# A change to a kernel

A Trainium2 kernel in Tile. Each change is traced through the code before it is run; then its result is given, and at the end why.

## The inputs

From the reference program:

~~~python
kernel_name = 'mk_gnn_preln_d1_gnn_r8_8262ed'
_drawn_inputs = setup_inputs
def setup_inputs(seed: int=0):
    np.random.seed(seed)
    _w = jnp.asarray
    def _rec_inputs():
        import jax
        import jax.numpy as jnp
        _gk = jax.random.key(seed)
        x = -0.0002117 + 1 * jax.random.normal(jax.random.fold_in(_gk, 1), (6250, 512), jnp.float32)
        src = jax.random.randint(jax.random.fold_in(_gk, 2), (100000,), 0, 6250, jnp.int32)
        dst = jax.random.randint(jax.random.fold_in(_gk, 3), (100000,), 0, 6250, jnp.int32)
        _o = jnp.argsort(dst, stable=True)
        src = src[_o]
        dst = dst[_o]
        return (x, src, dst)
    x, src, dst = _rec_inputs()
    def _L0_gnn_setup():
        import jax, jax.numpy as jnp
        import numpy as np
        N = 6250
        E = 20000
        D = 512
        H = 512
        NEG_SLOPE = 0.01
        def _cheb_norm(src, dst, n):
            deg = jax.ops.segment_sum(jnp.ones((src.shape[0],), jnp.float32), src, num_segments=n)
            dinv = jnp.where(deg > 0, jax.lax.rsqrt(jnp.maximum(deg, 1.0)), 0.0)
            return -dinv[src] * dinv[dst]
        def _cheb_conv(x, src, dst, norm, W0, W1, b):
            def prop(h):
                return jax.ops.segment_sum(h[src] * norm[:, None], dst, num_segments=x.shape[0])
            out = x @ W0
            tx1 = prop(x)
            out = out + tx1 @ W1
            return out + b
        def _layer_norm(x, gamma, beta, eps=1e-05):
            mu = jnp.mean(x, axis=-1, keepdims=True)
            var = jnp.mean(jnp.square(x - mu), axis=-1, keepdims=True)
            return (x - mu) * jax.lax.rsqrt(var + eps) * gamma + beta
        key = jax.random.key(seed)
        ks = jax.random.split(key, 8)
        s_in = 1.0 / np.sqrt(D)
        s_h = 1.0 / np.sqrt(H)
        x = jax.random.normal(ks[0], (N, D), jnp.float32)
        edge_index = jax.random.randint(ks[1], (2, E), 0, N, dtype=jnp.int64)
        return {'x': x, 'W1_0': jax.random.normal(ks[2], (D, H), jnp.float32) * s_in, 'W1_1': jax.random.normal(ks[3], (D, H), jnp.float32) * s_in, 'b1': jnp.zeros((H,), jnp.float32), 'gamma': jnp.ones((H,), jnp.float32), 'beta': jnp.zeros((H,), jnp.float32), 'W2_0': jax.random.normal(ks[4], (H, H), jnp.float32) * s_h, 'W2_1': jax.random.normal(ks[5], (H, H), jnp.float32) * s_h, 'b2': jnp.zeros((H,), jnp.float32), 'edge_index': edge_index}
    _L0_gnn_all = _L0_gnn_setup()
    _L0_gnn_in = {k: v for k, v in _L0_gnn_all.items() if k in ('W1_0', 'W1_1', 'b1', 'gamma', 'beta', 'W2_0', 'W2_1', 'b2')}
    del _L0_gnn_all
    return {'x': x, 'src': src, 'dst': dst, 'L0_gnn_W1_0': _L0_gnn_in['W1_0'], 'L0_gnn_W1_1': _L0_gnn_in['W1_1'], 'L0_gnn_b1': _L0_gnn_in['b1'], 'L0_gnn_gamma': _L0_gnn_in['gamma'], 'L0_gnn_beta': _L0_gnn_in['beta'], 'L0_gnn_W2_0': _L0_gnn_in['W2_0'], 'L0_gnn_W2_1': _L0_gnn_in['W2_1'], 'L0_gnn_b2': _L0_gnn_in['b2']}
def setup_inputs(seed=0):
    import zlib
    import numpy as np
    out = dict(_drawn_inputs(seed))
    spreads = {'L0_gnn_b1': (0.0, 0.1),
     'L0_gnn_gamma': (1.0, 0.2),
     'L0_gnn_beta': (0.0, 0.1),
     'L0_gnn_b2': (0.0, 0.1)}
    factors = {}
    for name, (base, spread) in spreads.items():
        noise = np.random.default_rng([zlib.crc32(name.encode()), seed]).standard_normal(out[name].shape)
        drawn = base * np.exp(spread * noise) if base else spread * noise
        out[name] = jnp.asarray(drawn.astype(out[name].dtype))
    for name, factor in factors.items():
        out[name] = (out[name] * factor).astype(out[name].dtype)
    return out
~~~

## The kernel

This version passes the check below. Parts that the changes do not touch are left out, as marked.

~~~python
import math
from contextlib import ExitStack
from itertools import zip_longest
import concourse.bass as bass
import concourse.tile as tile
from concourse import mybir
from concourse._compat import with_exitstack
F32 = mybir.dt.float32
BF = mybir.dt.bfloat16
I32 = mybir.dt.int32
U8 = mybir.dt.uint8
AF = mybir.ActivationFunctionType
OP = mybir.AluOpType
# ... lines 14 to 18 left out
P = 128
# ... lines 20 to 23 left out
Q = 32
NQ = P // Q
STEP = 3
DRIFT = 32
RE = 14
RAW = 76
PAD = 16
LATE = 3
AHEAD_OF = 27
JOIN = 12
FIRST = 4
# ... lines 35 to 40 stand in the diff
    slots, prev, last = list(range(lent)), [-1] * lent, {}
    size = most
    while len(slots) < 2 * chunks:
        for k in range(size):
# ... lines 45 to 54 stand in the diff
    KD = D // P
    for lo in range(0, P, Q):
        of = bass.AP(tensor=w.tensor, offset=w.offset + (lo // Q) * P * D, ap=[[D, Q], [Q * D, KD], [1, D]])
        nc.sync.dma_start(t[lo : lo + Q], of)
@with_exitstack
def gnn_kernel(
    ctx: ExitStack,
# ... lines 62 to 74 left out
):
    nc = tc.nc
    N, D = x.shape
    E = src.shape[0]
    NB = -(-N // P)
# ... lines 80 to 82 left out
    KD = D // P
    NC = -(-E // P)
    NG = -(-NC // P)
    TAIL = E % P
    NU = -(-NC // STEP)
    NS = -(-NU // NQ)
    unit = [max(0, NU - NQ * (NS - g)) for g in range(NS + 1)]
    rows = [min(P, N - i * P) for i in range(NB)]
    LAST = 18
    W = D + PAD
    const = ctx.enter_context(tc.tile_pool(name="const", bufs=1))
    dram = ctx.enter_context(tc.tile_pool(name="dram", bufs=1, space=bass.MemoryType.DRAM))
    def dup(ap, n):
        return bass.AP(tensor=ap.tensor, offset=ap.offset, ap=[[0, n], [1, ap.shape[0]]])
    tab = [dram.tile([n, w], F32, name=f"tab{i}") for i, (n, w) in enumerate(((NB * P, W), (N + 1, D)))]
    zero_row = (NB - LATE) * P
    assert N < NB * P
    ident = const.tile([P, P], F32, name="ident")
    iota_r = const.tile([P, P], F32, name="iota_r")
    ones = const.tile([P, 1], F32, name="ones")
    eps = const.tile([P, 1], F32, name="eps")
    root_eps = const.tile([P, 1], F32, name="root_eps")
    dinv = const.tile([P, NB], F32, name="dinv")
    ndinv = const.tile([P, NB], F32, name="ndinv")
    sdinv = const.tile([P, NB], F32, name="sdinv")
    root = const.tile([P, NB], F32, name="root")
    ln = const.tile([P, 2, NB], F32, name="ln")
    dlx = const.tile([P, 1 + STEP * NQ * NS + 1], F32, name="dlx")
    first = const.tile([P, NQ * NS + 1], F32, name="first")
    node_of = const.tile([P, NS], F32, name="node_of")
    minus = const.tile([P, 1], F32, name="minus")
# ... lines 114 to 118 left out
    sidx = const.tile([P, NC], I32, name="sidx")
    w_sb = [const.tile([P, KD, D], F32, name=f"w{i}") for i in range(2)]
# ... lines 121 to 124 left out
    quads = const.tile([P, 4 * P], BF, name="quads")
    src_hi = const.tile([P, RAW], F32, name="src_hi")
    p_id = const.tile([P, 1], F32, name="p_id")
    stay = ExitStack()
    places = stay.enter_context(tc.tile_pool(name="places", bufs=1)).tile([P, RE + NB, W], F32, name="places")
    w_at = NB - 2 * KD
    R = RE + w_at
# ... lines 132 to 140 stand in the diff
    src_i = ep.tile([EP, EJ], I32, name="src_i")
    diff = ep.tile([P, P], F32, name="diff")
    FG = NC // P - (E % (P * P) == 0)
    chunks = [ep.tile([P, NG, P], I32, name=name) for name in ("src_c", "dst_c")]
    def load_chunks(t, ids, lo, hi):
        nc.sync.dma_start(t[:, lo:hi, :], ids[lo * P * P : hi * P * P].rearrange("(g c e) -> c g e", c=P, e=P))
# ... lines 147 to 165 left out
    def load_x(i0, n):
        t = places[:, RE + i0 : RE + i0 + n, :D]
        full = sum(r == P for r in rows[i0 : i0 + n])
        if full:
            nc.sync.dma_start(t[:, :full, :],
                              x[i0 * P : (i0 + full) * P, :].rearrange("(i p) d -> p i d", p=P))
        for lo, hi in parts(rows[i0 + n - 1]) if full < n else ():
            at = (i0 + full) * P
            nc.sync.dma_start(t[lo:hi, full, :], x[at + lo : at + hi, :])
# ... lines 175 to 209 left out
    nc.gpsimd.iota(iota_r, pattern=[[1, P]], base=0, channel_multiplier=0,
                   allow_small_or_imprecise_dtypes=True)
# ... lines 212 to 223 left out
    with tc.tile_pool(name="turn_ps", bufs=1, space=bass.MemoryType.PSUM) as wps:
        with tc.issue_after(made.ins), tc.issue_after(rooted.ins):
            copied, turned = turn_src(wps, f, 0, 1)
    raw, issued, begun = FIRST, 0, []
    def gather_raw(after=None):
        nonlocal issued
        while issued < min(raw, X + RE + NB):
# ... lines 231 to 238 left out
            if after is not None:
                tc.add_manual_dep(got.ins, after.ins.name,
# ... lines 241 to 245 left out
    def open_to(t, after=None):
# ... lines 247 to 279 left out
    def turn_rest(wps):
        turn_src(wps, chunks[0].bitcast(F32)[:, 1:], 1, NG)
    def turn_dst(wps):
        with tc.issue_after(copied.ins):
            low = ep.tile([P, P], I32, name="low")
            nc.vector.tensor_single_scalar(low, chunks[0][:, 0, :], P - 1, op=OP.bitwise_and)
            nc.vector.tensor_copy(src_lo, low)
            nc.vector.tensor_copy(pick[:, :QUADS], ident[:, :QUADS])
            nc.vector.memset(dlx[:, 0:1], 0.0)
            nc.vector.memset(dlx[:, 1 + NC :], float(N))
        turned = chunks[1].bitcast(F32)
        nc.vector.tensor_scalar_add(turned, chunks[1], 1.0)
        dl_ps = wps.tile([P, NG * P], F32, name="dl_ps")
        for g in range(NG):
# ... lines 294 to 300 stand in the diff
        for q in range(NQ):
            for g, n in ((0, 1), (1, NS - 1)):
                at = STEP * (unit[g] + q)
                nc.tensor.matmul(row_ps[q * Q : (q + 1) * Q, g : g + n], last.to_broadcast([P, Q]),
                                 dlx[:, at : at + STEP * NQ * (n - 1) + 1 : STEP * NQ], start=True, stop=True)
        p_i = ep.tile([P, 1], I32, name="p_i")
        p_j = ep.tile([P, 1], F32, name="p_j")
        nc.vector.tensor_copy(p_i, p_id)
        nc.vector.tensor_single_scalar(p_i, p_i, Q - 1, op=OP.bitwise_and)
        nc.vector.tensor_copy(p_j, p_i)
        nc.vector.tensor_scalar(node_of, row_ps, p_j, None, op0=OP.add)
        nc.vector.tensor_scalar_mul(minus, last, -1.0)
        high = ep.tile([P, RAW], I32, name="high")
        nc.vector.tensor_single_scalar(high, sidx[:, :RAW], 7, op=OP.arith_shift_right)
        nc.vector.tensor_copy(src_hi, high)
    some = [*groups[:6], (groups[6][0], NB - LAST - groups[6][0])]
# ... lines 317 to 322 left out
    both = ep.tile([P, NB, 2, 2], F32, name="both")
    with tc.tile_pool(name="deg", bufs=1) as dp, tc.tile_pool(name="onehot", bufs=2) as ohp, tc.tile_pool(
        name="deg_ps", bufs=1, space=bass.MemoryType.PSUM
    ) as dps:
# ... lines 327 to 339 left out
        for g in range(EJ // (2 * GJ)):
# ... lines 341 to 362 left out
            if g in (1, 2):
                with tc.tile_pool(name="turn_ps", bufs=3 - g, space=bass.MemoryType.PSUM) as wps:
# ... lines 365 to 371 left out
    with tc.tile_pool(name="fold", bufs=1) as dp, tc.tile_pool(
        name="fold_ps", bufs=1, space=bass.MemoryType.PSUM
    ) as dps:
# ... lines 375 to 380 left out
        some = dp.tile([P, NB], F32, name="some")
        nc.vector.tensor_scalar_max(root, deg, 1.0)
        nc.scalar.activation(root, root, AF.Sqrt)
        nc.vector.tensor_single_scalar(some, deg, 0.0, op=OP.is_gt)
# ... lines 385 to 387 left out
    for i0, n in others:
# ... lines 389 to 397 left out
        nc.vector.tensor_copy(places[:, RE + i0 : RE + i0 + n, D : D + 1], dinv[:, cols, None])
        make_table(i0, n)
    early = NB - LAST
    nc.sync.dma_start(tab[0][: early * P, D : D + 1].rearrange("(i p) o -> p i o", p=P), dinv[:, :early, None])
    nc.vector.tensor_mul(sc[:, 0, :], rs_all, dinv)
    nc.vector.tensor_mul(sc[:, 1, :], nb_all, dinv)
    edges.close()
    unseen = const.tile([1, 1], I32, name="unseen")
    n_unseen = usual_path(tc, locals())
    stay.close()
    with tc.If(n_unseen > 0):
        general_path(tc, x, src, dst, bias1, bias2, gam, bet, w_sb, (W1_1, W1_0), (W2_1, W2_0), dinv, ndinv, ident, iota_r,
# ... lines 410 to 423 stand in the diff
    UN = STEP * P * N / E
    mean = [UN * u for u in unit[:NS]] + [N]
    drift = [0] + [DRIFT] * (NS - 2) + [min(DRIFT, int(mean[NS - 1]) - (NB - 1) * P - 1), 0]
    assert drift[NS - 1] >= Q // 2
    inside = []
    for i, r in enumerate(rows):
        some = [g for g in range(NS) if mean[g] - drift[g] <= i * P + r and mean[g + 1] + drift[g + 1] > i * P]
        inside.append(range(some[0], some[-1] + 1))
    with ExitStack() as es:
        pool = es.enter_context(tc.tile_pool(name="main", bufs=2))
        psum = es.enter_context(tc.tile_pool(name="main_ps", bufs=2, space=bass.MemoryType.PSUM))
        es.enter_context(tc.manual_schedule(engines={PE, POOL, SP}))
        is_lo, found, looked, gathered, ahead = [], 0, 0, X + places.shape[1], 0
        behind, behind_rows, summed, members = {}, {}, {}, []
        own_h, own_x, agg, placed, started, pre, late, theres = {}, {}, {}, {}, {}, {}, {}, {}
        SHIFTED = D - D % P
        lidx = pool.tile([P, NC - SHIFTED], I32, name="lidx", bufs=1)
        eidx = pool.tile([P, AHEAD_OF], I32, name="eidx", bufs=1)
# ... lines 442 to 454 stand in the diff
            k = layer * NC + t
            return lent[k] if k < X else places[:, slot(k), :D]
        def gather_to(layer, summed_to):
            nonlocal gathered
            t = gathered
            while t < NC and prev[layer * NC + t] < layer * NC + summed_to:
                own_scale = layer == 0 and t >= RAW
                nc.gpsimd.indirect_dma_start(
                    out=places[:, slot(t), :] if own_scale else zr(layer, t), out_offset=None,
                    in_=x if layer == 0 and t < RAW else tab[layer],
                    in_offset=bass.IndirectOffsetOnAxis(
                        ap=lidx[:, t - SHIFTED : t - SHIFTED + 1] if layer and t >= SHIFTED else sidx[:, t : t + 1], axis=0))
# ... lines 467 to 486 left out
        def find(tag):
# ... lines 488 to 494 left out
            is_lo.append(pool.tile([P, D], F32, name="xt").rearrange("p (j e) -> p j e", j=4))
            nc.vector.tensor_scalar(is_lo[-1], ps, p_id, None, op0=OP.is_equal)
            found += 4
        def look_up(tag):
# ... lines 499 to 501 left out
            at_lo = psum.tile([P, 4, P], F32, name=tag)
            at = looked
            assert at + 4 <= gathered
            where = is_lo.pop(0)
            for j in range(4):
                nc.tensor.matmul(at_lo[:, j, : 2 * NB], where[:, j, :], sc.rearrange("p k b -> p (k b)"),
                                 start=True, stop=True)
            is_hi = pool.tile([P, D], F32, name="t")[:, : 4 * NB].rearrange("p (j b) -> p j b", j=4)
            nc.vector.tensor_tensor(is_hi, src_hi[:, at : at + 4, None].to_broadcast([P, 4, NB]),
                                    iota_r[:, None, :NB].to_broadcast([P, 4, NB]), op=OP.is_equal)
            both = pool.tile([P, D], F32, name="h", bufs=HELD)[:, : 8 * NB].rearrange("p (j k b) -> p j k b", j=4, k=2)
            nc.vector.tensor_tensor(both, at_lo[:, :, : 2 * NB].rearrange("p j (k b) -> p j k b", k=2),
                                    is_hi[:, :, None, :].to_broadcast([P, 4, 2, NB]), op=OP.mult)
            ac = pool.tile([P, 4, 2], F32, name="ac", bufs=4)
            nc.vector.tensor_reduce(ac, both, AX.X, OP.add)
            for j in range(4):
                nc.scalar.activation(zr(0, at + j), zr(0, at + j), AF.Relu, bias=ac[:, j, 1:2], scale=ac[:, j, 0:1])
            looked += 4
        def load_h(layer, i, to):
            own_h[i] = to
            of, r = tab[layer], rows[i]
            pitch = of.shape[1]
            start = of.offset + (i * P + (layer == 1 and i >= NB - LATE)) * pitch
            if r < P:
                nc.vector.memset(to, 0.0)
            for k, n, m in ((0, r // Q, Q), (r // Q, 1, r % Q)):
                for lo in range(0, P if n * m else 0, Q):
                    at = start + k * Q * pitch + (lo // Q) * P
# ... lines 530 to 542 stand in the diff
            for lo, hi in parts(rows[i]):
                nc.sync.dma_start(own_x[i][lo:hi], x[i * P + lo : i * P + hi, :])
        def products(u_ps, hT, w, r, start, stop, some=range(KD)):
            for kc in some:
                nc.tensor.matmul(u_ps[:r], hT[:, kc, :r], w[:, kc, :], start=(start and kc == 0),
                                 stop=(stop and kc == KD - 1))
        def load_early(layer, i):
            if i > min(EARLY):
                load_h(layer, i, pool.tile([P, D], F32, name="pre", bufs=len(EARLY) - 1))
            else:
                load_h(layer, i, lent[0] if layer else pool.tile([P, D], F32, name="xt"))
            if layer == 0 and i >= NB - LATE:
# ... lines 555 to 563 stand in the diff
            if layer == 0:
                nc.vector.tensor_add(pre[i][:r], u_ps[:r], bias1[:r])
            else:
                nc.vector.scalar_tensor_tensor(u_ps[:r], u_ps[:r], root[:r, i : i + 1], bias2[:r], op0=OP.mult, op1=OP.add)
# ... lines 568 to 575 stand in the diff
            same = sum(len(c) == STEP for c in chunk)
            for q, k in ((0, same), (same, n - same)):
                assert k < 2 or len(chunk[q]) == len(chunk[q + k - 1])
                if k > 0:
# ... lines 580 to 587 stand in the diff
            if not some:
                return None
            ps = psum.tile([P, LATE, P], F32, name="hT_ps")
            ones_of = sel.bitcast(BF).rearrange("p q s (e w) -> p q s e w", w=2)
            for q in some:
                t, n = chunk[q][0], len(chunk[q])
                for bs in (range(2), range(2, LATE)):
                    w = len(bs)
                    hot = pool.tile([P, D], F32, name="t").bitcast(BF)[:, : n * w * P].rearrange(
                        "p (k b e) -> p k b e", k=n, b=w)
                    nc.vector.tensor_tensor(hot, e_src[:, t : t + n, bs[0] : bs[-1] + 1, None].to_broadcast([P, n, w, P]),
                                            iota_r[:, None, None, :].to_broadcast([P, n, w, P]), op=OP.is_equal)
                    for b in bs:
                        for k in range(n):
                            nc.tensor.matmul(ps[:, b, q * Q : (q + 1) * Q], hot[:, k, b - bs[0], :], ones_of[:, q, k, :, 1],
                                             start=(k == 0), stop=(k == n - 1))
            cnt = pool.tile([P, D], F32, name="h", bufs=HELD)[:, : LATE * P].rearrange("p (b e) -> p b e", b=LATE)
            w = len(some) * Q
            nc.vector.tensor_copy(cnt[:, :, :w], ps[:, :, :w])
            return cnt
        def scale(sel, chunk, of=(0, NQ)):
            at = chunk[0][0]
            start = max(chunk[of[0]][0], RAW)
            end = chunk[min(of[1], len(chunk)) - 1][-1] + 1
            if end <= start:
                return
            each = sel.rearrange("p q s e -> p (q s) e")
            cut = sorted({start, end} | {t for t in range(start + 1, end) if slot(t) != slot(t - 1) + 1})
            for lo, hi in zip(cut, cut[1:]):
                v = each[:, lo - at : hi - at, :]
                k = slot(lo)
                last = nc.vector.tensor_tensor(
                    v, v, places[:, k : k + hi - lo, D : D + 1].to_broadcast([P, hi - lo, Q]), op=OP.mult)
            return last
        def sums(layer, g, sel, chunk, cnt=None, some=None, opens=True, closes=True):
# ... lines 623 to 627 left out
            if some is None:
                some = [(s, q) for s in range(STEP) for q in range(n) if s < len(chunk[q])]
            for s, q in some:
                rows_of = zr(layer, chunk[q][s])
                to = ps[q * Q : (q + 1) * Q, :]
                members.append(nc.tensor.matmul(
                    to, sel[:, q, s, :], rows_of, start=(s == 0),
                    stop=(s == len(chunk[q]) - 1 and (cnt is None or chunk[q][0] >= AHEAD_OF))))
            for b in range(LATE if cnt is not None else 0):
                r = rows[NB - LATE + b]
                for q in range(n):
                    if chunk[q][0] < AHEAD_OF:
                        members.append(nc.tensor.matmul(ps[q * Q : (q + 1) * Q, :], cnt[:r, b, q * Q : (q + 1) * Q],
# ... lines 641 to 654 stand in the diff
                                                    -(1.0 + i * P), op0=OP.subtract, op1=OP.is_equal)
            return there
        def place(layer, i, some):
            r = rows[i]
            ps = psum.tile([P, KD, P], F32, name="hT_ps")
            there = theres.pop(i) if i in theres else spots(i, some)
            all_of = []
            for kc in range(KD):
                for t, g in zip(there, some):
                    m = Q * (unit[g + 1] - unit[g])
# ... lines 665 to 671 stand in the diff
            r = rows[END]
            at = pool.tile([P, D], F32, name="xt")[:, :r]
            nc.vector.tensor_scalar_add(at, iota_r[:, :r], 1.0 + END * P)
            ps = psum.tile([P, D], F32, name="u_ps")[:, :r]
            nc.tensor.matmul(ps, ones.to_broadcast([P, P]), own_row.pop(0)[:, :r], start=True, stop=True)
            for g, t in end_there.items():
                m = Q * (unit[g + 1] - unit[g])
                nc.vector.scalar_tensor_tensor(t[:m], at[:m], node_of[:m, g : g + 1], ps[:m], op0=OP.is_equal,
                                               op1=OP.mult)
# ... lines 681 to 687 stand in the diff
                    nc.tensor.matmul(placed[END][:, kc, :r], agg[g][:m, kc * P : (kc + 1) * P], end_there[g][:m],
                                     start=(g == inside[END][0] and kc == 0),
                                     stop=(g == inside[END][-1] and kc == KD - 1))
        def end_block(layer):
            r = rows[END]
            aT = pool.tile([P, KD, P], F32, name="hT", bufs=1)
            ps = placed.pop(END)
            for lo in range(0, KD, KD // 2):
                nc.vector.tensor_copy(aT[:, lo : lo + KD // 2, :r], ps[:, lo : lo + KD // 2, :r])
            return aT
        def end_products(aT):
            r = rows[END]
            o = pool.tile([P, D], F32, name="t")
            own = pre.pop(END)
            for lo in range(0, D, D // 2):
                cols = slice(lo, lo + D // 2)
                u_ps = psum.tile([P, D], F32, name="u_ps")[:, : D // 2]
# ... lines 705 to 712 left out
        def finish(layer, i, v):
# ... lines 714 to 728 left out
            nc.scalar.activation(sd[:r], mv[:r, 1:2], AF.Sqrt, bias=eps[:r])
# ... lines 730 to 732 left out
            nc.vector.scalar_tensor_tensor(v, v, rs[:r], bet[:r], op0=OP.mult, op1=OP.add)
            t = late[i] if i in late else pool.tile([P, D], F32, name="t")
            nc.scalar.activation(t[:r], v, AF.Copy, scale=sdinv[:r, i : i + 1])
            behind_rows[0] = nc.vector.scalar_tensor_tensor(t[:r], v, dinv[:r, i : i + 1], t[:r], op0=OP.mult, op1=OP.max)
            at = i * P + (i in late)
            for lo, hi in parts(r):
                nc.sync.dma_start(tab[1][at + lo : at + hi, :], t[lo:hi])
# ... lines 740 to 749 stand in the diff
            if i not in started:
                started[i] = psum.tile([P, D], F32, name="u_ps")
                begun.add(i)
            products(started[i], aT, w1, rows[i], i in begun and some[0] == 0, some[-1] == KD - 1, some)
            if some[-1] == KD - 1:
                begun.discard(i)
                finish(layer, i, started.pop(i))
        def dense(layer, i, hT, aT):
            if hT is not None:
                own_part(layer, i, hT)
            second(layer, i, aT)
        def check():
# ... lines 762 to 772 left out
                    ps = psum.tile([P, D], F32, name="u_ps")[0:1, :num]
# ... lines 774 to 777 left out
            of = pool.tile([P, D], F32, name="xt")[0:1, :]
# ... lines 779 to 781 left out
            of = pool.tile([P, D], F32, name="xt")[0:1, :]
# ... lines 783 to 791 left out
            for j, (lo, hi) in enumerate(halves):
                up = pool.tile([P, D], F32, name="xt")[:, : P - 1]
                nc.vector.tensor_sub(up, ident[:, 1:], ident[:, : P - 1])
                ps = psum.tile([P, D], F32, name="u_ps")[: P - 1, : hi - lo]
                nc.tensor.matmul(ps, up, dlx[:, 1 + lo : 1 + hi], start=True, stop=True)
                ok = pool.tile([P, D], F32, name="xt")[: P - 1, : hi - lo]
                nc.vector.tensor_single_scalar(ok, ps, 0.0, op=OP.is_lt)
                nc.vector.tensor_reduce(unsorted[: P - 1, j : j + 1], ok, AX.X, OP.add)
                yield
            ps = psum.tile([P, D], F32, name="u_ps")[0:1, 0:1]
            for j in range(2):
                nc.tensor.matmul(ps, unsorted[: P - 1, j : j + 1], ones[: P - 1, 0:1], start=(j == 0), stop=(j == 1))
            nc.vector.tensor_copy(wrong[:, n : n + 1], ps)
            n += 1
# ... lines 806 to 812 stand in the diff
            look_up("u_ps")
            find("ps")
        for layer in range(2):
            if layer == 1:
# ... lines 817 to 823 stand in the diff
                    load_turned(nc, w_late[:, 1], W2_0)
                if layer == 0 and g == NS - 4:
                    nc.sync.dma_start(w_late[:, 0], W2_1.rearrange("(k p) d -> p k d", p=P))
                if layer == 0:
                    look_up("hT_ps")
# ... lines 829 to 834 stand in the diff
                        for k, hT, aT in rest:
                            dense(layer, k, hT, aT)
                        rest = []
                    while inside[at_i].stop <= g:
                        due.append((at_i, turn(layer, at_i, rest)))
                        rest = []
# ... lines 841 to 861 stand in the diff
                        if g > 0 and chunk[0][0] < AHEAD_OF:
                            order.enter_context(tc.issue_after(behind_rows[0].ins))
                        cnt = count_late(sel, chunk)
                if g < NS - 2:
# ... lines 866 to 871 stand in the diff
                        half = [[(s, q) for s in range(STEP) for q in range(at, at + NQ // 2)] for at in (0, NQ // 2)]
                        step = [half[0][:-2], half[0][-2:], half[1]]
                    else:
                        step = [[(s, q) for q in range(NQ)] for s in range(STEP)]
                    sums(layer, g, sel, chunk, None, step[0] + step[1], True, False)
                    second(layer, *due.pop())
                    sums(layer, g, sel, chunk, None, step[2], False, True)
                if layer == 0 and g == 12:
                    own_row[0] = pool.tile([P, D], F32, name="xt")
                    nc.vector.tensor_scalar_mul(own_row[0][:, : rows[END]], ident[:, : rows[END]], ndinv[:, END : END + 1])
                if layer == 0 and g == 13:
                    end_matrices()
                if layer == 0 and g == 1:
                    assert STEP * unit[g + 1] >= X
                    load_rest(3)
                    for k in range(AHEAD):
                        load(0, k)
                    load_rest(4)
                if layer == 0 and g == NS - 16:
                    with tc.issue_after(scaled.ins):
                        shift(0, SHIFTED)
                        shift(SHIFTED, NC)
# ... lines 894 to 900 stand in the diff
                    if g < NS - JOIN - 1:
                        left.append((k, hT, aT))
                    else:
                        dense(layer, k, hT, aT)
                if layer == 0:
                    look_up("hT_ps")
                    find("hT_ps")
                    if g >= NS // 2:
                        next(checking, None)
                for k, at in EARLY.items():
# ... lines 911 to 917 stand in the diff
                        started[NB - 1] = psum.tile([P, D], F32, name="u_ps")
                        nc.tensor.matmul(started[NB - 1][:r], ident[:r, :r], pre[NB - 1][:r], start=True, stop=False)
                    if layer == 0:
                        gather_ahead(STEP * unit[g + 1])
                    assert i == NB - 2 and inside[i].stop < NS
                    aT = turn(layer, i)
                    if layer == 0:
                        with tc.issue_after(behind[1].ins), tc.issue_after(scaled.ins), tc.issue_after(behind_rows[0].ins):
                            scale(*chosen[g + 1], (0, NQ // 2))
                    last, at = chosen.pop(g + 1)
                    assert len(at) == NQ and min(len(c) for c in at) > 1
                    head = [(s, q) for s in range(STEP) for q in range(NQ // 2)][:-1]
                    one = [(STEP - 1, NQ // 2 - 1)] + [(s, NQ - 1) for s in range(len(at[NQ - 1]))]
                    two = [(s, NQ // 2) for s in range(STEP)]
# ... lines 932 to 954 left out
def general_path(tc, x, src, dst, bias1, bias2, gam, bet, w_sb, w_first, w_late, dinv, ndinv, ident, iota_r, eps,
# ... lines 956 to 958 left out
    N, D = x.shape
    E = src.shape[0]
    NB = -(-N // P)
    NC = -(-E // P)
    EP = 125
    EJ = E // EP
    KD = D // P
    NS = NC + NB - 1
    NG = -(-NS // P)
    TAIL = NC * P - E
    rows = [min(P, N - i * P) for i in range(NB)]
    const = ctx.enter_context(tc.tile_pool(name="g_const", bufs=1))
    ones = const.tile([P, P], F32, name="g_ones")
# ... lines 972 to 975 left out
    dram = ctx.enter_context(tc.tile_pool(name="g_dram", bufs=1, space=bass.MemoryType.DRAM))
# ... lines 977 to 981 left out
    w_sb = list(w_sb)
    for k, w in enumerate(w_late):
        w_sb.append(const.tile([P, KD, D], F32, name=f"w_late{k}"))
# ... lines 985 to 987 left out
    sidx = const.tile([P, NG * P], I32, name="sidx_g")
# ... lines 989 to 991 left out
    ep = edges.enter_context(tc.tile_pool(name="g_edges", bufs=1))
# ... lines 993 to 1016 left out
    with tc.tile_pool(name="step_ps", bufs=1, space=bass.MemoryType.PSUM) as sps:
# ... lines 1018 to 1021 left out
        at = ep.tile([P, 2, NB], F32, name="at")
# ... lines 1023 to 1030 left out
        full = ep.tile([P, NB], F32, name="full")
# ... lines 1032 to 1034 left out
        nc.vector.scalar_tensor_tensor(n_st, n_st, 1.0, full, op0=OP.add, op1=OP.mult)
# ... lines 1036 to 1050 left out
        wide = [P, NG, NB]
# ... lines 1052 to 1086 left out
    def products(pool, psum, h, r, i, wz, wu, table, add):
        hT_ps = psum.tile([P, KD, P], F32, name="hT_ps")
        for kc in range(KD):
            nc.tensor.transpose(hT_ps[:, kc, :r], h[:r, kc * P : (kc + 1) * P], ident[:r, :r])
        hT = pool.tile([P, KD, P], F32, name="hT")
        nc.scalar.activation(hT[:, :, :r], hT_ps[:, :, :r], AF.Copy)
        z_ps = psum.tile([P, D], F32, name="z_ps")
        u_ps = psum.tile([P, D], F32, name="u_ps")
# ... lines 1095 to 1101 left out
    with tc.tile_pool(name="l1", bufs=2) as pool, tc.tile_pool(
# ... lines 1103 to 1115 left out
    with tc.tile_pool(name="group", bufs=1) as gp, tc.tile_pool(
        name="group_ps", bufs=1, space=bass.MemoryType.PSUM
    ) as gps:
        with tc.If(n_off > 0):
            hi_f = gp.tile([EP, EJ], F32, name="hi_f")
            before = gp.tile([P, P], F32, name="before")
            place = gp.tile([P, NB], F32, name="place")
# ... lines 1123 to 1149 left out
    with tc.tile_pool(name="rows", bufs=3) as rp, tc.tile_pool(
# ... lines 1151 to 1168 left out
    def propagate(table, tag):
        with tc.tile_pool(name=f"p{tag}", bufs=4) as pool, tc.tile_pool(
            name=f"p{tag}_ps", bufs=4, space=bass.MemoryType.PSUM
        ) as psum:
            blocks = ()
            for t in range(NS):
                if t % LOADED == 0:
                    n = min(LOADED, NS - t)
                    _, blocks = nc.values_load_multi_w_load_instructions(
# ... lines 1178 to 1184 left out
                sel = pool.tile([P, P], F32, name="sel")
# ... lines 1186 to 1192 left out
    with tc.tile_pool(name="l2", bufs=3) as pool, tc.tile_pool(
# ... lines 1194 to 1221 left out
def kernel(**inputs):
# ... lines 1223 to 1229 left out
    for name in _INS:
        a = _np.ascontiguousarray(inputs[name])
        arrays[f"in_{name}_dram"] = a
        args.append(nc.dram_tensor(f"in_{name}_dram", a.shape, _mybir.dt.from_np(a.dtype), kind="ExternalInput").ap())
    for i, (shape, dtype) in enumerate(_OUTS):
        dt = _mybir.dt.from_np(_np.dtype(dtype))
        args.append(nc.dram_tensor(f"out_{i}_dram", shape, dt, kind="ExternalOutput").ap())
# ... lines 1237 to 1241 left out
~~~

## The check

Each version is built for the chip and then run in the instruction-level simulator with its race detector on. The run must end, and the outputs must be finite and agree with the reference within bounds. A version can fail by a data race, a semaphore race, a deadlock, NaN or inf, wrong values, a read of memory that it has not written, or a refusal by the build. The simulator fills memory that was never written with NaN and refuses most reads of bytes that still belong to an earlier tile. Tile gives a tile its slot at its first write; tiles of one tag take their slots in the order in which the code first writes them, while other ready work may be reordered; a deadlock over slots is found when the kernel is built.

## Change 1, to the kernel above

~~~diff
--- before.py
+++ after.py
@@ -35,6 +35,9 @@
 SPREAD = 16
 WIDE = 35
 NARROW = 26
+DROP = 8
+NEAR = 18
+FAR = (9, 4)
 def parts(r):
     return [(lo, hi) for lo, hi in ((0, r - r % 16), (r - r % 16, r)) if lo < hi]
 def ring(chunks, lent, most, full):
@@ -45,10 +48,8 @@
             prev.append(last.get(k, -1))
             last[k] = len(slots)
             slots.append(k)
-        if size == most:
-            size = full
-        elif len(slots) > most + 2 * full:
-            size -= 2 if size > WIDE else 3 if size > NARROW and len(slots) > chunks + full else 0
+        layer, at = divmod(len(slots), chunks)
+        size = full if chunks - at > 3 * full else max(NARROW if layer else WIDE, size - DROP)
     return slots[: 2 * chunks], prev[: 2 * chunks]
 def load_turned(nc, t, w):
     D = w.shape[1]
@@ -132,9 +133,6 @@
     w_late = places[:, R:, :D].rearrange("p (i k) d -> p i k d", i=2)
     lent = [t[:, k, :] for t in w_sb for k in range(KD)] + [bias1, bias2, gam, bet]
     X = len(lent)
-    nodes_ps = stay.enter_context(tc.tile_pool(name="nodes_ps", bufs=1, space=bass.MemoryType.PSUM)).tile(
-        [P, D], F32, name="nodes_ps")
-    assert NQ * NS + 1 <= D - P
     edges = ctx.enter_context(ExitStack())
     edges.enter_context(tc.manual_schedule(engines={SP}))
     ep = edges.enter_context(tc.tile_pool(name="edges", bufs=1))
@@ -294,7 +292,7 @@
             nc.tensor.transpose(dl_ps[:, g * P : (g + 1) * P], turned[:, g, :], ident)
         nc.scalar.activation(dlx[:, 1 : 1 + NC], dl_ps[:, :NC], AF.Copy)
         last = ident[:, P - 1 : P]
-        first_ps = nodes_ps[:, : NQ * NS + 1]
+        first_ps = wps.tile([P, NQ * NS + 1], F32, name="first_ps")
         nc.tensor.matmul(first_ps, last.to_broadcast([P, P]), dlx[:, 0 : STEP * NQ * NS + 1 : STEP], start=True, stop=True)
         nc.vector.tensor_copy(first, first_ps)
         row_ps = wps.tile([P, NS], F32, name="row_ps")
@@ -410,14 +408,14 @@
                      eps, out)
 def usual_path(tc, have):
     nc = tc.nc
-    (x, out, tab, root, ndinv, sidx, dlx, iota_r, w_sb, W2_1, W2_0, w_late, ident, eps, ones, first, nodes_ps, node_of, minus,
+    (x, out, tab, root, ndinv, sidx, dlx, iota_r, w_sb, W2_1, W2_0, w_late, ident, eps, ones, first, node_of, minus,
      unsorted, dinv, sdinv, bias1, bias2, gam, bet, unseen, unit, N, E, D, NB, NC, NU, NS, KD, rows, places, R,
      load_rest, sc, pick, quads, src_hi, zero_row, p_id, lent, X, src, W) = (
-        have[n] for n in ("x out tab root ndinv sidx dlx iota_r w_sb W2_1 W2_0 w_late ident eps ones first nodes_ps node_of "
+        have[n] for n in ("x out tab root ndinv sidx dlx iota_r w_sb W2_1 W2_0 w_late ident eps ones first node_of "
                           "minus unsorted dinv sdinv bias1 bias2 gam bet unseen unit N E D NB NC NU NS KD rows places "
                           "R load_rest sc pick quads src_hi zero_row p_id lent X src W").split())
     AHEAD = 2
-    HELD = 4
+    HELD = 3
     SOON = range(3, 6)
     EARLY = {NB - 4: NS - 13, NB - 3: NS - 11, NB - 2: NS - 9, NB - 1: NS - 7}
     ACT = mybir.EngineType.Activation
@@ -442,13 +440,15 @@
         e_src = pool.tile([P, AHEAD_OF, LATE], F32, name="e_src", bufs=1)
         END = NB - 1
         end_there = {g: pool.tile([P, rows[END]], F32, name=f"end_there{g}", bufs=1) for g in inside[END]}
-        own_row, begun = {}, set()
+        own_row, begun, loaded = {}, set(), set()
         LATER = places.shape[1] - R
         def together(name, some):
             for one in some[:-1]:
                 tc.add_to_no_dep_group(name, one.ins)
             tc.declare_fence(some[-1].ins, group=name)
-        slots, prev = ring(NC, X, R + LATER, R)
+        slots, prev = ring(NC, X, R + LATER, R - 2)
+        odd_hT = places[:, R - 1, :D].rearrange("p (k i) -> p k i", k=KD)
+        odd_there = places[:, R - 2, :D].rearrange("p (k i) -> p k i", k=KD)
         def slot(k):
             return slots[k]
         def zr(layer, t):
@@ -530,13 +530,14 @@
                     nc.sync.dma_start(to[lo : lo + m, k * P : (k + n) * P].rearrange("i (a d) -> i a d", d=P),
                                       bass.AP(tensor=of.tensor, offset=at, ap=[[pitch, m], [Q * pitch, n], [1, P]]))
         def load(layer, i):
-            if i not in EARLY:
+            if i not in EARLY and (layer, i) not in loaded:
+                loaded.add((layer, i))
                 load_h(layer, i, pool.tile([P, D], F32, name="h", bufs=HELD))
-        def own(layer, i):
+        def own(layer, i, far=False):
             pre[i] = own_h[i]
-            hT = pool.tile([P, KD, P], F32, name="hT", bufs=1)
-            nc.vector.transpose(hT.rearrange("p k (a i) -> p k a i", i=Q),
-                                own_h.pop(i).rearrange("p (a k d) -> p k a d", a=NQ, d=Q))
+            hT = odd_hT if far and i % 2 else pool.tile([P, KD, P], F32, name="hT", bufs=1)
+            behind[4] = nc.vector.transpose(hT.rearrange("p k (a i) -> p k a i", i=Q),
+                                            own_h.pop(i).rearrange("p (a k d) -> p k a d", a=NQ, d=Q))
             return hT
         def load_x(i):
             own_x[i] = pool.tile([P, D], F32, name="xt")
@@ -555,9 +556,9 @@
                 late[i] = own_h[i]
             if layer == 1:
                 load_x(i)
-        def own_part(layer, i, hT, name="an_ps", bufs=1):
+        def own_part(layer, i, hT, name="an_ps"):
             r = rows[i]
-            u_ps = psum.tile([P, D], F32, name=name, bufs=bufs)
+            u_ps = psum.tile([P, D], F32, name=name)
             for kc in range(KD):
                 nc.tensor.matmul(u_ps, hT[:, kc, :], (w_late[:, 1] if layer else w_sb[1])[:, kc, :],
                                  start=(kc == 0), stop=(kc == KD - 1))
@@ -568,8 +569,8 @@
                 nc.vector.tensor_add(pre[i][:r], u_ps[:r], own_x.pop(i)[:r])
         def choose(g):
             at, n = unit[g], unit[g + 1] - unit[g]
-            node = nodes_ps[:, D - P :].rearrange("p (q e) -> p q e", q=NQ)
-            nc.vector.tensor_tensor(node[:, :n, :], nodes_ps[:, at : at + n, None].to_broadcast([P, n, Q]),
+            node = pool.tile([P, NQ, Q], F32, name="node", bufs=1)
+            nc.vector.tensor_tensor(node[:, :n, :], first[:, at : at + n, None].to_broadcast([P, n, Q]),
                                     iota_r[:, None, :Q].to_broadcast([P, n, Q]), op=OP.add)
             sel = pool.tile([P, NQ, STEP, Q], F32, name="sel", bufs=3)
             chunk = [range(STEP * (at + q), min(STEP * (at + q + 1), NC)) for q in range(n)]
@@ -580,8 +581,8 @@
                     w = len(chunk[q])
                     of = dlx[:, 1 + chunk[q][0] : 2 + chunk[q][0]]
                     of = bass.AP(tensor=of.tensor, offset=of.offset, ap=[of.ap[0], [STEP, k], [1, w], [0, Q]])
-                    nc.vector.tensor_tensor(sel[:, q : q + k, :w, :], of,
-                                            node[:, q : q + k, None, :].to_broadcast([P, k, w, Q]), op=OP.is_equal)
+                    behind[3] = nc.vector.tensor_tensor(sel[:, q : q + k, :w, :], of,
+                                                                    node[:, q : q + k, None, :].to_broadcast([P, k, w, Q]), op=OP.is_equal)
             return sel, chunk
         def count_late(sel, chunk):
             some = [q for q, c in enumerate(chunk) if c[0] < AHEAD_OF]
@@ -641,14 +642,16 @@
                                                         late[NB - LATE + b][:r], start=False, stop=(b == LATE - 1)))
             if closes:
                 together(f"sums{layer}_{g}", members)
-                wide = layer == 0 and g < SOON.stop + 2 and g % 2
+                wide = 3 * layer <= g < NS - NEAR and g % 2
                 agg[g] = pool.tile([P, D], F32, name="pre" if wide else "agg", bufs=3)
                 w = D // 2 if g == NS - 1 else D
                 for lo in range(0, D, w):
                     nc.scalar.activation(agg[g][: n * Q, lo : lo + w], ps[: n * Q, lo : lo + w], AF.Copy)
-        def spots(i, some):
+        def spots(i, some, far=False):
             r = rows[i]
-            there = [pool.tile([P, P], F32, name="there", bufs=3) for _ in some]
+            assert len(some) <= 3
+            there = [odd_there[:, k, :] if far and i % 2 else pool.tile([P, P], F32, name="there", bufs=3)
+                     for k in range(len(some))]
             for t, g in zip(there, some):
                 m = Q * (unit[g + 1] - unit[g])
                 behind[1] = nc.vector.tensor_scalar(t[:m, :r], iota_r[:m, :r], node_of[:m, g : g + 1],
@@ -665,7 +668,7 @@
                     all_of.append(nc.tensor.matmul(ps[:, kc, :r], agg[g][:m, kc * P : (kc + 1) * P], t[:m, :r],
                                                    start=(g == some[0]), stop=(g == some[-1])))
             together(f"place{layer}_{i}", all_of)
-            aT = pool.tile([P, KD, P], F32, name="aT", bufs=1)
+            aT = pool.tile([P, KD, P], F32, name="aT")
             behind[2] = nc.vector.tensor_copy(aT[:, :, :r], ps[:, :, :r])
             return aT
         def end_matrices():
@@ -681,7 +684,7 @@
         def place_end(some):
             r = rows[END]
             if END not in placed:
-                placed[END] = psum.tile([P, KD, P], F32, name="an_ps", bufs=1)
+                placed[END] = psum.tile([P, KD, P], F32, name="an_ps")
             for g in some:
                 m = Q * (unit[g + 1] - unit[g])
                 for kc in range(KD):
@@ -740,10 +743,10 @@
         def turn(layer, i, left=()):
             if layer == 1 and i not in EARLY:
                 load_x(i)
-            if i + AHEAD < NB:
-                load(layer, i + AHEAD)
             for k, hT, aT in left:
                 dense(layer, k, hT, aT)
+            for k in range(i, min(i + AHEAD + 1, NB)):
+                load(layer, k)
             return place(layer, i, inside[i])
         def second(layer, i, aT, some=range(KD)):
             w1 = w_late[:, 0] if layer else w_sb[0]
@@ -806,7 +809,7 @@
             ok = pool.tile([P, D], F32, name="xt")[0:1, 0:1]
             nc.vector.tensor_reduce(ok, wrong[:, :n], AX.X, OP.add)
             nc.vector.tensor_single_scalar(unseen, ok, 0.0, op=OP.is_gt)
-        checking = check()
+        checking, scaled = check(), None
         find("ps")
         find("ps")
         for k in range(2):
@@ -817,7 +820,7 @@
                 gathered = AHEAD_OF
                 for i in range(AHEAD):
                     load(layer, i)
-            i, chosen, left = 0, {}, []
+            i, chosen, left, done, far_left = 0, {}, [], set(), []
             for g in range(NS - 1):
                 gather_to(layer, STEP * unit[g])
                 if layer == 0 and g == NS // 2:
@@ -829,6 +832,7 @@
                     find("hT_ps")
                     assert looked >= min(RAW, STEP * unit[g + 1])
                 due = []
+                far = FAR[layer] <= g < NS - NEAR
                 def finished():
                     at_i, rest = i, left
                     if g == NS - JOIN or inside[at_i].stop > g:
@@ -841,21 +845,48 @@
                         at_i += 1
                     return at_i, []
                 soon = layer == 0 and g in SOON
-                if not soon:
+                if far and left:
+                    far_left, left = [[k, g - 1, aT, hT] for k, hT, aT in left], []
+                if g == NS - NEAR:
+                    for k, _, aT, hT in far_left:
+                        if layer == 1 and k not in own_x:
+                            load_x(k)
+                        dense(layer, k, hT or own(layer, k), aT)
+                    far_left = []
+                if not (soon or far):
                     i, left = finished()
                 if g == NS - 2 and layer == 0:
                     assert i >= NB - LATE and gathered == NC
                     gather_ahead(STEP * unit[g])
                 sel, chunk = chosen.pop(g) if g in chosen else choose(g)
-                if layer == 0:
+                def scale_for(k, some):
                     with ExitStack() as order:
                         for ins in behind.values():
                             order.enter_context(tc.issue_after(ins.ins))
-                        scaled = scale(sel, chunk)
+                        done.add(k)
+                        return scale(*some)
+                if layer == 0 and g not in done:
+                    scaled = scale_for(g, (sel, chunk))
                 with ExitStack() as order:
                     if layer == 1 and g == 0:
                         order.enter_context(tc.issue_after(behind_rows[0].ins))
-                    chosen[g + 1] = choose(g + 1)
+                    for k in range(g + 1, g + (3 if far else 2)):
+                        if layer == 0 and far and k == g + 2:
+                            scaled = scale_for(g + 1, chosen[g + 1])
+                        if k not in chosen:
+                            chosen[k] = choose(k)
+                if far:
+                    k = i
+                    while inside[k].stop <= g:
+                        if k not in theres:
+                            theres[k] = spots(k, inside[k], True)
+                        k += 1
+                    for one in far_left:
+                        if one[1] == g - 1 and one[3] is None:
+                            one[3] = own(layer, one[0], True)
+                            if layer == 1:
+                                load_x(one[0])
+                    prepared = [behind[3], behind[1]] + ([scaled] if layer == 0 else []) + ([behind[4]] if 4 in behind else [])
                 cnt = None
                 if layer == 1:
                     with ExitStack() as order:
@@ -866,6 +897,22 @@
                     sums(layer, g, sel, chunk, cnt)
                     if soon:
                         i, left = finished()
+                    if far:
+                        with ExitStack() as order:
+                            for ins in prepared:
+                                order.enter_context(tc.issue_after(ins.ins))
+                            for k, _, aT, hT in [one for one in far_left if one[1] <= g - 2]:
+                                if layer == 1 and k not in own_x:
+                                    load_x(k)
+                                dense(layer, k, hT, aT)
+                            far_left = [one for one in far_left if one[1] > g - 2]
+                            while inside[i].stop < g:
+                                far_left.append([i, g, place(layer, i, inside[i]), None])
+                                i += 1
+                        k = i
+                        while inside[k].stop <= g:
+                            load(layer, k)
+                            k += 1
                 else:
                     assert len(due) == 1 and due[0][0] == NB - 3 and all(len(c) == STEP for c in chunk)
                     if layer:
@@ -894,7 +941,7 @@
                 if layer == 0:
                     look_up("hT_ps")
                     find("hT_ps")
-                if g < NS - JOIN - 1 and inside[i].stop <= g + 1:
+                if not far and g < NS - JOIN - 1 and inside[i].stop <= g + 1 and i not in theres:
                     theres[i] = spots(i, inside[i])
                 for k, aT in due:
                     hT = None if k in EARLY else own(layer, k)
@@ -911,7 +958,7 @@
                     if g == at - 2:
                         load_early(layer, k)
                     if g == at:
-                        own_part(layer, k, own(layer, k), "u_ps", 2)
+                        own_part(layer, k, own(layer, k), "u_ps")
                 if g == NS - 2:
                     if layer == 0:
                         r = rows[NB - 1]
~~~

### Trace

1. Hunks in order.
- Constants DROP=8, NEAR=18, FAR=(9,4).
- `ring`: new size rule for slots of `places`.
- `nodes_ps` bank removed. `first_ps` becomes a tile of `wps`. `choose` reads SBUF `first` and writes a new tag `node` (512 B).
- HELD 4 to 3: tag `h`.
- `ring(..., R - 2)`; `odd_hT` and `odd_there` are slots 54 and 53 of `places`.
- `load` keeps a `loaded` set; `own` and `spots` take `far`.
- `an_ps` goes from 1 to 2 buffers, `aT` from 1 to 2.
- `agg` in tag `pre` over a wider range of g.
- `turn` loads i..i+2, after the dense work.
- `scale_for`, two-ahead `choose`, and `far_left` for g from FAR[layer] to 47.

2. Numbers: NB=49, NC=782, NU=261, NQ=4, NS=66, unit[0]=0, unit[g]=4g-3, KD=4, X=12, R=14+41=55, LATER=8. UN=24, so mean[g]=96g-72. inside[0]=0..2, inside[1]=1..3, inside[2]=3..5; the stops run 3, 4, 6, 7, 8, 10, 11, 12, with three groups each, so `assert len(some) <= 3` holds for them.

3. Ring. The rounds end at 75, 128, ..., 658, 703, 740, 775, 810. At g=64, `gather_to` gets 3·253=759. Chunk 781 sits in slot 6, whose previous user is 746 < 759, so `gathered == NC` holds. Slots 53 and 54 hold chunks 65 and 66 in the first round, summed at g=6, and are next written at g≥10. No later round reaches past slot 52, which closes the aliasing question.

4. PSUM. The `main_ps` tags `hT_ps`, `u_ps`, `ps` and `an_ps` take two banks each, eight in all; the bank given up by `nodes_ps` pays for the second `an_ps`. `first_ps` is 265 fp32, one bank, in place of the removed one. The lines deciding which `turn_ps` pool `turn_dst` gets are left out; at bufs=1 the count is unchanged. `choose` now reads `first`, filled by `nc.vector.tensor_copy(first, first_ps)`. Its index stays at or below 260 of 265, and all its operands are legal for VectorE.

5. SBUF. HELD gives back 2048 B, `aT` takes 2048 B and `node` 512 B: net +512 B. Several const tiles are left out, so no total can be formed.

6. Tag `h`, three slots. Its users are `load`, `both` in `look_up`, and `cnt` in `count_late`. Can three slots hold what must be live together in layer 0? A loaded block i lives past `own`, because `pre[i] = own_h[i]` and `own_part` does `nc.vector.tensor_add(pre[i][:r], u_ps[:r], bias1[:r])`. It is therefore released no earlier than dense(i).

7. Look-ups by hand. Two run before the loop (chunks 0..7), and each g has three printed calls: one before the assert, one after the sums, one after the due loop. Hence g=0 covers 8..19, g=1 20..31, g=2 32..43. In g=3 the first call covers 44..47 and the second 48..51. RAW=76, so these calls are needed. The assert `looked >= min(RAW, STEP * unit[g + 1])` asks for 51 at g=4, which cannot be met without the call for 48..51 or a later one.

8. Loads by hand. At g=1, `for k in range(AHEAD): load(0, k)` takes slots for blocks 0 and 1. At g=3, `soon` is true (SOON=3..5), so `finished()` runs after sums(3). inside[0].stop=3, so turn(0,0,[]) runs. Its loop `range(i, min(i + AHEAD + 1, NB))` skips 0 and 1, already loaded, and loads 2. All three `h` slots now hold blocks 0, 1 and 2.

9. Next in code is `look_up("hT_ps")` for chunks 48..51. Its `both` tile is tag `h`, first written after load 2, so it needs a slot released by block 0, 1 or 2. When does block 0 go? In g=3 the due loop calls own(0,0), and since g < NS-JOIN-1=53 the block goes to `left`. At g=4, `far` is false (FAR[0]=9) and `soon` is true, so `finished()` again waits until after `sums(layer, g, sel, chunk, cnt)`. Only then does turn(0,1,left) run dense(0). Blocks 1 and 2 go later still.

10. Does sums(4) need the blocked look-up? unit[4]=13 and unit[5]=17, so its chunks are 39..50. Chunks 48, 49 and 50 are rewritten by `nc.scalar.activation(zr(0, at + j), ..., bias=ac..., scale=ac...)`, whose `ac` reduces that very `both`. PE is in `manual_schedule`, so sums(4) precedes dense(0) on its queue. The cycle: `both`(48) waits for block 0's slot; block 0 waits for dense(0) on PE; dense(0) stands behind sums(4); sums(4) waits for the activations fed by `both`(48).

11. Could reordering break it? First writes of one tag keep code order, and load 2 sits on SP, also manually scheduled, so `both` cannot overtake it. Under HELD=4 the same moment held blocks 0, 1, 2 plus one `both`: exactly four. Moving the loads behind `dense` in `turn` helps at g=4 but not at g=3, where `left` is empty.

12. Remaining places. Layer 1 at g=0..2: blocks 0 and 1 plus one `cnt` fit three slots, because each earlier `cnt` is freed by its sums. Far steady state: g=16 holds blocks 8, 9, 10 in `h` and two `aT`; dense(8) at g=17 precedes place(10), so it fits. `odd_hT` for block 5 is read by dense(5) at g=13 and rewritten by own(7) at g=14, a dependency through the `places` tile. `sel` at g+2 takes the slot of g-1, whose sums come earlier on PE. `scaled` is set at g=9 before `prepared` uses it: chunks from 99 are past RAW.

13. Weighing: the shortage of `h` slots at g=3 of layer 0 depends on no timing, and the cycle passes through PE's fixed order. SBUF space is another open point, at +512 B. The forecast is a deadlock over slots, found while building.

Verdict before the run: it deadlocks (chance of passing: 6 in 100).

### Result

The version deadlocked.

~~~text
DeadlockException: Deadlock detected!
Tile hT_1869 (needed by I-1870, InstStreamTranspose from kernel.py::539) is waiting for a slot of tag 'hT' (without tag= or offset=, a tile's tag is its name) of pool 'main' (bufs=1); all of that tag's slots are held by hT_1709.
Tile t_1771 (needed by I-1772, InstTensorTensor from kernel.py::510) is waiting for a slot of tag 't' (without tag= or offset=, a tile's tag is its name) of pool 'main' (bufs=2); all of that tag's slots are held by t_1689, t_1716.
Tile node_2143 (needed by I-2144, InstTensorTensor from kernel.py::573) is waiting for a slot of tag 'node' (without tag= or offset=, a tile's tag is its name) of pool 'main' (bufs=1); all of that tag's slots are held by node_2063.
Tile sel_2065 (needed by I-2066, InstTensorTensor from kernel.py::584) is waiting for a slot of tag 'sel' (without tag= or offset=, a tile's tag is its name) of pool 'main' (bufs=3); all of that tag's slots are held by sel_1647, sel_1787, sel_1943.
Tile there_2001 (needed by I-2004, InstTensorScalarPtr from kernel.py::657) is waiting for a slot of tag 'there' (without tag= or offset=, a tile's tag is its name) of pool 'main' (bufs=3); all of that tag's slots are held by there_1703, there_1704, there_1705.
Tile h_1691 (needed by I-1692, InstTensorTensor from kernel.py::513) is waiting for a slot of tag 'h' (without tag= or offset=, a tile's tag is its name) of pool 'main' (bufs=3); all of that tag's slots are held by h_1443, h_1448, h_1664.
Tile hT_ps_1726 (needed by I-1727, InstMatmult from kernel.py::493) is waiting for a slot of tag 'hT_ps' (without tag= or offset=, a tile's tag is its name) of pool 'main_ps' (bufs=2); all of that tag's slots are held by hT_ps_1684, hT_ps_1711.
If the tiles on a line above must be live at the same time, raise bufs= for their tag or give some of them another tag.
  line 1284, in kernel: with _tile.TileContext(nc) as tc:
~~~

## Trying a fix

Steps 8 to 10 found it: `h_1691` is `both` for chunk 48; holders `h_1443`, `h_1448`, `h_1664` are blocks 0, 1 and 2. Block 3, loaded at g=4, would starve `both` for chunk 60 likewise. Limiting `turn` while look-ups remain costs no SBUF.

~~~diff
--- before.py
+++ after.py
@@ -746,5 +746,5 @@
             for k, hT, aT in left:
                 dense(layer, k, hT, aT)
-            for k in range(i, min(i + AHEAD + 1, NB)):
+            for k in range(i, min(i + AHEAD + (looked >= RAW), NB)):
                 load(layer, k)
             return place(layer, i, inside[i])
~~~

At g=3 only blocks 0 and 1 hold `h`; at g=4 block 2 is loaded behind dense(0), so each `both` keeps a third slot. Look-ups reach 76 during g=5, so g=6 loads blocks 3 and 4, and layer 1 loads as before. The far section was recounted at no more than three blocks. Remaining risks are the 512 B of SBUF, whose total rests on left-out lines, and a fault in the far ordering that the build had not reached. Chance of passing: 66 in 100.

The patched version passed the check.

The run confirms that holding back blocks 2 and 3 breaks the circle and that the extra SBUF fits; the patched version was not run on a chip. The patch cures the fault for the check. It gives up early loads: block 2 moves from g=3 to g=4, block 3 from g=4 to g=6, so of the two blocks that g=6 loads only block 4 comes as it did before the patch. `HELD = 4` is another place, untested, and costs 2048 B. That look-ups end at 76 rests partly on left-out lines.

## Why change 1 failed

Two rules decide it: first writes within a tag keep code order, as the section on the check states, and PE keeps issue order, because the code puts it in `manual_schedule`. So a tile whose release lies behind blocked PE work cannot free its slot. Before the change, a fourth `h` slot stood beside the three loaded blocks and served each `both`.

On a chip. The build stops while the instructions are being ordered, so no program exists and nothing reaches a chip.

The trace in hindsight. The forecast was right. Steps 8 to 10 decided it, and their recounts hold: look-ups at 44..47 and 48..51, unit[4]=13, unit[5]=17 and sums over 39..50.

Step 11 is wrong where it says that moving the loads behind `dense` "helps at g=4". There turn(0,1,left) also loads block 3, so blocks 1, 2 and 3 would fill `h` before the look-up for 60..63, which sums(5) needs.

Step 10's link through `sums(4)` is real, but by the message PE stops earlier, at the last `find` of g=3, which waits for an `hT_ps` slot. Both slots hold `at_lo` tiles, for chunks 48..51 and 52..55, that wait for their `both`; dense(0) stands behind that `find` too.

Steps 4 and 5 left `turn_ps` and the SBUF total open because of left-out lines. The message names slots only, and the patched version, which keeps every tag and buffer count of the change, fits.

To carry over. When a change lowers the buffer count of a shared tag, or keeps more of its tiles live, count every user of that tag at each trip where most are live. Then check whether the release of every tile that holds a slot waits, directly or through an engine's fixed order and other slots, for work that needs the blocked tile.
